# Tidying of names in the delta and FFN stages: unused handles dropped and a per-step fill-count constant renamed

A Trainium2 kernel in raw Bass, reviewed for correctness before it was run.

## The reference

~~~python
import numpy as np
import jax
import jax.numpy as jnp
def _softmax(x, axis=-1):
    return jax.nn.softmax(x, axis=axis)
def _gelu(x):
    return jax.nn.gelu(x, approximate=True)
def _silu(x):
    return jax.nn.silu(x)
def _sigmoid(x):
    return jax.nn.sigmoid(x)
def _layernorm(x, axis=-1, eps=1e-05):
    m = jnp.mean(x, axis=axis, keepdims=True)
    v = jnp.var(x, axis=axis, keepdims=True)
    return (x - m) / jnp.sqrt(v + eps)
def _scatter_add(tgt, idx, src, axis=0):
    return tgt.at[idx].add(src)
def _segment_sum(src, seg, n):
    return jax.ops.segment_sum(src, seg, n)
kernel_name = 'mk_seq_postln_d1_jaxref_r4_667b9b'
def setup_inputs(seed: int=0):
    np.random.seed(seed)
    _w = jnp.asarray
    def _L0_attn_setup():
        import jax, jax.numpy as jnp
        import numpy as np
        from jax.scipy.linalg import solve_triangular
        B, L, D, H = (1, 512, 256, 4)
        DK = DV = D // H
        CONV = 4
        FIR_S, FIR_M, FIR_L = (3, 15, 63)
        CHUNK = 32
        def _l2norm(x):
            return x * jax.lax.rsqrt(jnp.sum(x * x, -1, keepdims=True) + 1e-06)
        def _short_conv(x, w):
            K = w.shape[-1]
            l = x.shape[1]
            xp = jnp.pad(x, ((0, 0), (K - 1, 0), (0, 0)))
            y = sum((xp[:, j:j + l, :] * w[:, j] for j in range(K)))
            return jax.nn.silu(y)
        def _fir(x, filt):
            b, l, h, d = x.shape
            K = filt.shape[-1]
            xf = jnp.transpose(x.reshape(b, l, h * d), (0, 2, 1))
            y = jax.lax.conv_general_dilated(xf, filt.reshape(h * d, 1, K), (1,), [(K - 1, 0)], feature_group_count=h * d)
            return jnp.transpose(y, (0, 2, 1)).reshape(b, l, h, d)
        def _delta_rule_chunkwise(q, k, v, beta):
            b, h, Lq, dk = q.shape
            c = CHUNK
            n = Lq // c
            q = _l2norm(q)
            k = _l2norm(k)
            v = v * beta[..., None]
            kb = k * beta[..., None]
            rs = lambda t: t.reshape(b, h, n, c, t.shape[-1])
            qc, kc, vc, kbc = (rs(q), rs(k), rs(v), rs(kb))
            tri_strict = jnp.tril(jnp.ones((c, c), bool), -1)
            A = jnp.where(tri_strict, -(kbc @ jnp.swapaxes(kc, -1, -2)), 0.0)
            eye = jnp.eye(c, dtype=q.dtype)
            M = eye - A
            T = solve_triangular(M, jnp.broadcast_to(eye, M.shape), lower=True)
            u = T @ vc
            w = T @ kbc
            causal = jnp.tril(jnp.ones((c, c), bool))
            def step(S, inp):
                q_i, k_i, u_i, w_i = inp
                attn = jnp.where(causal, q_i @ jnp.swapaxes(k_i, -1, -2), 0.0)
                u_adj = u_i - w_i @ S
                o_i = q_i @ S + attn @ u_adj
                return (S + jnp.swapaxes(k_i, -1, -2) @ u_adj, o_i)
            S0 = jnp.zeros((b, h, dk, v.shape[-1]), q.dtype)
            mv = lambda t: jnp.moveaxis(t, 2, 0)
            _, o = jax.lax.scan(step, S0, (mv(qc), mv(kc), mv(u), mv(w)))
            return jnp.moveaxis(o, 0, 2).reshape(b, h, Lq, -1)
        def _rmsnorm(x, w, eps=1e-05):
            return x * jax.lax.rsqrt(jnp.mean(x * x, -1, keepdims=True) + eps) * w
        key = jax.random.key(seed)
        ks = jax.random.split(key, 16)
        wn = lambda k, shape, s: jax.random.normal(k, shape, jnp.float32) * s
        def fir_init(k, K):
            f = jnp.zeros((H, DV, K), jnp.float32).at[..., -1].set(1.0)
            return f + wn(k, (H, DV, K), 0.01)
        return {'hidden_states': jax.random.normal(ks[0], (B, L, D), jnp.float32), 'Wq': wn(ks[1], (D, D), 0.02), 'Wk': wn(ks[2], (D, D), 0.02), 'Wv': wn(ks[3], (D, D), 0.02), 'Wb': wn(ks[4], (H, D), 0.02), 'conv_q': wn(ks[5], (D, CONV), 0.1), 'conv_k': wn(ks[6], (D, CONV), 0.1), 'conv_v': wn(ks[7], (D, CONV), 0.1), 'fir_s': fir_init(ks[8], FIR_S), 'fir_m': fir_init(ks[9], FIR_M), 'fir_l': fir_init(ks[10], FIR_L), 'gate_w': wn(ks[11], (H, 5, D), 1.0 / np.sqrt(D)), 'gate_b': jnp.zeros((H, 5), jnp.float32), 'log_temp': jnp.zeros((H, 1), jnp.float32), 'eps_param': jnp.full((H, 1), 0.02, jnp.float32), 'norm_w': jnp.ones((DV,), jnp.float32), 'Wo': wn(ks[12], (D, D), 0.02)}
    _L0_attn_in = _L0_attn_setup()
    def _L0_ffn_setup():
        import jax, jax.numpy as jnp
        import numpy as np
        D_IN, D_HID = (256, 1024)
        def _ternary(key, shape):
            return jax.random.randint(key, shape, -1, 2).astype(jnp.float32)
        def _tlin(x, w, s):
            return jnp.einsum('bsi,oi->bso', x, w) * s
        key = jax.random.key(seed)
        ks = jax.random.split(key, 12)
        inv = lambda fan: 1.0 / np.sqrt(fan).astype(np.float32)
        return {'x': jax.random.normal(ks[0], (4, 512, D_IN), dtype=jnp.float32), 'w1_w': _ternary(ks[1], (D_HID, D_IN)), 'w1_s': jax.random.uniform(ks[2], (D_HID,), dtype=jnp.float32) * inv(D_IN), 'w2_w': _ternary(ks[3], (D_HID, D_IN)), 'w2_s': jax.random.uniform(ks[4], (D_HID,), dtype=jnp.float32) * inv(D_IN), 'h1_w': _ternary(ks[5], (D_HID, D_HID)), 'h1_s': jax.random.uniform(ks[6], (D_HID,), dtype=jnp.float32) * inv(D_HID), 'h2_w': _ternary(ks[7], (D_HID, D_HID)), 'h2_s': jax.random.uniform(ks[8], (D_HID,), dtype=jnp.float32) * inv(D_HID), 'w3_w': _ternary(ks[9], (D_IN, D_HID)), 'w3_s': jax.random.uniform(ks[10], (D_IN,), dtype=jnp.float32) * inv(D_HID)}
    _L0_ffn_in = _L0_ffn_setup()
    _d = {'L0_attn_hidden_states': _L0_attn_in['hidden_states'], 'L0_attn_Wq': _L0_attn_in['Wq'], 'L0_attn_Wk': _L0_attn_in['Wk'], 'L0_attn_Wv': _L0_attn_in['Wv'], 'L0_attn_Wb': _L0_attn_in['Wb'], 'L0_attn_conv_q': _L0_attn_in['conv_q'], 'L0_attn_conv_k': _L0_attn_in['conv_k'], 'L0_attn_conv_v': _L0_attn_in['conv_v'], 'L0_attn_fir_s': _L0_attn_in['fir_s'], 'L0_attn_fir_m': _L0_attn_in['fir_m'], 'L0_attn_fir_l': _L0_attn_in['fir_l'], 'L0_attn_gate_w': _L0_attn_in['gate_w'], 'L0_attn_gate_b': _L0_attn_in['gate_b'], 'L0_attn_log_temp': _L0_attn_in['log_temp'], 'L0_attn_eps_param': _L0_attn_in['eps_param'], 'L0_attn_norm_w': _L0_attn_in['norm_w'], 'L0_attn_Wo': _L0_attn_in['Wo'], 'L0_ffn_w1_w': _L0_ffn_in['w1_w'], 'L0_ffn_w1_s': _L0_ffn_in['w1_s'], 'L0_ffn_w2_w': _L0_ffn_in['w2_w'], 'L0_ffn_w2_s': _L0_ffn_in['w2_s'], 'L0_ffn_h1_w': _L0_ffn_in['h1_w'], 'L0_ffn_h1_s': _L0_ffn_in['h1_s'], 'L0_ffn_h2_w': _L0_ffn_in['h2_w'], 'L0_ffn_h2_s': _L0_ffn_in['h2_s'], 'L0_ffn_w3_w': _L0_ffn_in['w3_w'], 'L0_ffn_w3_s': _L0_ffn_in['w3_s']}
    _x0 = _d['L0_attn_hidden_states']
    _d['L0_attn_hidden_states'] = jax.random.normal(jax.random.fold_in(jax.random.key(seed), 1), (4, 2048, 256), dtype=_x0.dtype)
    del _x0
    return _d
def reference(L0_attn_hidden_states, L0_attn_Wq, L0_attn_Wk, L0_attn_Wv, L0_attn_Wb, L0_attn_conv_q, L0_attn_conv_k, L0_attn_conv_v, L0_attn_fir_s, L0_attn_fir_m, L0_attn_fir_l, L0_attn_gate_w, L0_attn_gate_b, L0_attn_log_temp, L0_attn_eps_param, L0_attn_norm_w, L0_attn_Wo, L0_ffn_w1_w, L0_ffn_w1_s, L0_ffn_w2_w, L0_ffn_w2_s, L0_ffn_h1_w, L0_ffn_h1_s, L0_ffn_h2_w, L0_ffn_h2_s, L0_ffn_w3_w, L0_ffn_w3_s):
    def _L0_attn_ref(hidden_states, Wq, Wk, Wv, Wb, conv_q, conv_k, conv_v, fir_s, fir_m, fir_l, gate_w, gate_b, log_temp, eps_param, norm_w, Wo):
        import jax, jax.numpy as jnp
        import numpy as np
        from jax.scipy.linalg import solve_triangular
        B, L, D, H = (1, 512, 256, 4)
        DK = DV = D // H
        CONV = 4
        FIR_S, FIR_M, FIR_L = (3, 15, 63)
        CHUNK = 32
        def _l2norm(x):
            return x * jax.lax.rsqrt(jnp.sum(x * x, -1, keepdims=True) + 1e-06)
        def _short_conv(x, w):
            K = w.shape[-1]
            l = x.shape[1]
            xp = jnp.pad(x, ((0, 0), (K - 1, 0), (0, 0)))
            y = sum((xp[:, j:j + l, :] * w[:, j] for j in range(K)))
            return jax.nn.silu(y)
        def _fir(x, filt):
            b, l, h, d = x.shape
            K = filt.shape[-1]
            xf = jnp.transpose(x.reshape(b, l, h * d), (0, 2, 1))
            y = jax.lax.conv_general_dilated(xf, filt.reshape(h * d, 1, K), (1,), [(K - 1, 0)], feature_group_count=h * d)
            return jnp.transpose(y, (0, 2, 1)).reshape(b, l, h, d)
        def _delta_rule_chunkwise(q, k, v, beta):
            b, h, Lq, dk = q.shape
            c = CHUNK
            n = Lq // c
            q = _l2norm(q)
            k = _l2norm(k)
            v = v * beta[..., None]
            kb = k * beta[..., None]
            rs = lambda t: t.reshape(b, h, n, c, t.shape[-1])
            qc, kc, vc, kbc = (rs(q), rs(k), rs(v), rs(kb))
            tri_strict = jnp.tril(jnp.ones((c, c), bool), -1)
            A = jnp.where(tri_strict, -(kbc @ jnp.swapaxes(kc, -1, -2)), 0.0)
            eye = jnp.eye(c, dtype=q.dtype)
            M = eye - A
            T = solve_triangular(M, jnp.broadcast_to(eye, M.shape), lower=True)
            u = T @ vc
            w = T @ kbc
            causal = jnp.tril(jnp.ones((c, c), bool))
            def step(S, inp):
                q_i, k_i, u_i, w_i = inp
                attn = jnp.where(causal, q_i @ jnp.swapaxes(k_i, -1, -2), 0.0)
                u_adj = u_i - w_i @ S
                o_i = q_i @ S + attn @ u_adj
                return (S + jnp.swapaxes(k_i, -1, -2) @ u_adj, o_i)
            S0 = jnp.zeros((b, h, dk, v.shape[-1]), q.dtype)
            mv = lambda t: jnp.moveaxis(t, 2, 0)
            _, o = jax.lax.scan(step, S0, (mv(qc), mv(kc), mv(u), mv(w)))
            return jnp.moveaxis(o, 0, 2).reshape(b, h, Lq, -1)
        def _rmsnorm(x, w, eps=1e-05):
            return x * jax.lax.rsqrt(jnp.mean(x * x, -1, keepdims=True) + eps) * w
        b, l, d = hidden_states.shape
        q = _short_conv(hidden_states @ Wq.T, conv_q).reshape(b, l, H, DK)
        k = _short_conv(hidden_states @ Wk.T, conv_k).reshape(b, l, H, DK)
        v_direct = _short_conv(hidden_states @ Wv.T, conv_v).reshape(b, l, H, DV)
        beta = jax.nn.sigmoid(hidden_states @ Wb.T)
        tp = lambda t: jnp.transpose(t, (0, 2, 1, 3))
        delta_out = tp(_delta_rule_chunkwise(tp(q), tp(k), tp(v_direct), jnp.transpose(beta, (0, 2, 1))))
        local_s = _fir(v_direct, fir_s)
        local_m = _fir(v_direct, fir_m)
        local_l = _fir(v_direct, fir_l)
        logits = jnp.einsum('bld,hpd->blhp', hidden_states, gate_w) + gate_b
        temp = jnp.exp(log_temp).reshape(1, 1, H, 1)
        probs = jax.nn.softmax(logits / temp, -1)
        eps = jnp.clip(eps_param, 0.0, 0.2).reshape(1, 1, H, 1)
        probs = probs * (1.0 - 5.0 * eps) + eps
        o = probs[..., 0:1] * local_s + probs[..., 1:2] * local_m + probs[..., 2:3] * local_l + probs[..., 3:4] * delta_out + probs[..., 4:5] * v_direct
        o = _rmsnorm(o, norm_w)
        return o.reshape(b, l, H * DV) @ Wo.T
    def _L0_ffn_ref(x, w1_w, w1_s, w2_w, w2_s, h1_w, h1_s, h2_w, h2_s, w3_w, w3_s):
        import jax, jax.numpy as jnp
        import numpy as np
        D_IN, D_HID = (256, 1024)
        def _ternary(key, shape):
            return jax.random.randint(key, shape, -1, 2).astype(jnp.float32)
        def _tlin(x, w, s):
            return jnp.einsum('bsi,oi->bso', x, w) * s
        h = jax.nn.silu(_tlin(x, w1_w, w1_s)) * _tlin(x, w2_w, w2_s)
        h = jax.nn.gelu(_tlin(h, h1_w, h1_s), approximate=False)
        h = jax.nn.gelu(_tlin(h, h2_w, h2_s), approximate=False)
        return _tlin(h, w3_w, w3_s)
    x = L0_attn_hidden_states
    x = _layernorm(x + _L0_attn_ref(x, L0_attn_Wq, L0_attn_Wk, L0_attn_Wv, L0_attn_Wb, L0_attn_conv_q, L0_attn_conv_k, L0_attn_conv_v, L0_attn_fir_s, L0_attn_fir_m, L0_attn_fir_l, L0_attn_gate_w, L0_attn_gate_b, L0_attn_log_temp, L0_attn_eps_param, L0_attn_norm_w, L0_attn_Wo), axis=-1)
    x = _layernorm(x + _L0_ffn_ref(x, L0_ffn_w1_w, L0_ffn_w1_s, L0_ffn_w2_w, L0_ffn_w2_s, L0_ffn_h1_w, L0_ffn_h1_s, L0_ffn_h2_w, L0_ffn_h2_s, L0_ffn_w3_w, L0_ffn_w3_s), axis=-1)
    return x
_drawn_inputs = setup_inputs
def setup_inputs(seed=0):
    import zlib
    import numpy as np
    out = dict(_drawn_inputs(seed))
    spreads = {'L0_attn_gate_b': (0.0, 0.721),
     'L0_attn_log_temp': (0.0, 0.8),
     'L0_attn_eps_param': (0.019999999552965164, 0.6),
     'L0_attn_norm_w': (1.0, 0.2)}
    factors = {'L0_attn_Wb': 4.478,
     'L0_ffn_w1_w': 8.0,
     'L0_ffn_w1_s': 8.0,
     'L0_ffn_w2_w': 8.0,
     'L0_ffn_w2_s': 8.0,
     'L0_ffn_h1_w': 8.0,
     'L0_ffn_h1_s': 8.0,
     'L0_ffn_h2_w': 8.0,
     'L0_ffn_h2_s': 8.0,
     'L0_ffn_w3_w': 8.0,
     'L0_ffn_w3_s': 8.0}
    for name, (base, spread) in spreads.items():
        noise = np.random.default_rng([zlib.crc32(name.encode()), seed]).standard_normal(out[name].shape)
        drawn = base * np.exp(spread * noise) if base else spread * noise
        out[name] = jnp.asarray(drawn.astype(out[name].dtype))
    for name, factor in factors.items():
        out[name] = (out[name] * factor).astype(out[name].dtype)
    return out
~~~

## The kernel before

This version passed the check below.

Parts that the change does not touch are left out, as marked.

~~~python
import concourse.bass as bass
from concourse import mybir
from contextlib import ExitStack
f32 = mybir.dt.float32
f32r = mybir.dt.float32r
i32 = mybir.dt.int32
ALU = mybir.AluOpType
ACT = mybir.ActivationFunctionType
AX = mybir.AxisListType
P = 128
BATCH, SEQ, D, HEADS = 4, 2048, 256, 4
DK = D // HEADS
KT = D // P
STEPS = SEQ // P
TOK = BATCH * P
CONV = 4
HALO = CONV - 1
XW = P + HALO
FIRS = (3, 15, 63)
NF = len(FIRS)
WIN = 64
FIRPAD = 3 * WIN
FCH = 8
CH = 32
NQ = P // CH
BH = BATCH * KT
NS = 2 * BH
GRP = STEPS * NS
SLOTS = GRP * NQ // P
BLOCK_PARTS = ((0, STEPS // 2), (STEPS // 2, 3 * STEPS // 4), (3 * STEPS // 4, STEPS))
HID = 1024
HT = HID // P
NGATE = HEADS * 5
NRAW = NGATE + HEADS + HEADS
LN_EPS = 1e-5
L2_EPS = 1e-6
C_ID, C_OFF, C_ATT, C_ONE, C_SEL, C_END = 0, P, 2 * P, 3 * P, 3 * P + CH, 3 * P + CH + 2
W1, W2, H1, H2, W3 = 0, KT * HID, 2 * KT * HID, 2 * KT * HID + HT * HID, 2 * KT * HID + 2 * HT * HID
W_END = W3 + HT * D
class Stage:
    def __init__(self, nc, sems):
        self.nc, self.ctx, self.sems = nc, ExitStack(), sems
    def sb(self, name, shape, dt=f32):
        return self.ctx.enter_context(self.nc.sbuf_tensor(name, shape, dt))
    def ps(self, name, shape):
        return self.ctx.enter_context(self.nc.psum_tensor(name, shape, f32))
    def sem(self, name):
        return self.sems.enter_context(self.nc.semaphore(name))
    def pair(self, name):
        return [self.sem(f"{name}{i}") for i in range(2)]
def row(ap, t):
    names = [f"a{i}" for i in range(len(ap.shape) - 1)]
    return ap[bass.ds(t, 1)].rearrange(f"o {names[0]} {' '.join(names[1:])} -> {names[0]} (o {names[1]}) {' '.join(names[2:])}")
def bcast(ap, n):
# ... lines 55 to 64 left out
def project(nc, sems, io, keep):
    st = Stage(nc, sems)
    with st.ctx:
# ... lines 68 to 97 left out
        NL = 4
        CB = 3 * KT
# ... lines 100 to 346 left out
def weights_fir(nc, sems, io, keep):
    st = Stage(nc, sems)
    with st.ctx:
# ... lines 350 to 370 left out
        NT = STEPS * BATCH
        NG = DK // FCH
        lgf = lg[:, :, :, :].rearrange("p t h f -> p (t h) f")
        turned_inv = prod[:, :].rearrange("p (s c i) -> p s c i", c=CH, i=CH)
        FIRST = [(WIN + 1 - k) // 16 * 16 for k in FIRS]
        NSUB = GRP // P
        HALF = NG // 2
        NWIN = 3 * BATCH
        EARLY = 3 * CH // 4
# ... lines 380 to 392 left out
        with nc.Block() as block:
# ... lines 394 to 474 left out
            def _(act):
                nc.scalar.activation(itemp[:, :], prm[:, NGATE:NGATE + HEADS], ACT.Exp, scale=-1.0).then_inc(exps, 1)
                nc.scalar.activation(beta[:, :, :], raw[:, :, NGATE:NGATE + HEADS], ACT.Exp, scale=-1.0).then_inc(exps, 1)
                blocks_in(act, io, keep, len(BLOCK_PARTS) - 1)
                act.wait_ge(to_exp, 1)
                nc.scalar.activation(lgf, lgf, ACT.Exp).then_inc(exps, 1)
# ... lines 481 to 503 left out
            def _(dve):
# ... lines 505 to 541 left out
                nc.vector.tensor_tensor(scales[:, 1, :, :].rearrange("p t (b h) -> p (t b) h", b=BATCH), rq[:, :, :],
                                        pw[:, :, 3, :].rearrange("p h t -> p t h"), ALU.mult)
                dve.wait_ge(tri_in, 16 * NQ * len(BLOCK_PARTS))
                dve.wait_ge(tables_out, 1)
                for i in range(1, CH):
# ... lines 547 to 566 left out
            def _(pool):
                for i in range(2):
                    nc.gpsimd.memset(toe[i][:, :, :, :], 0.0).then_inc(toe_zero, 1)
                pool.wait_ge(tri_in, 16 * NQ * len(BLOCK_PARTS))
                for i in range(CH - 1):
                    last = nc.gpsimd.memset(tri[:, :, i, i + 1:CH], 0.0)
# ... lines 573 to 592 left out
def delta(nc, sems, io, keep):
    st = Stage(nc, sems)
    with st.ctx:
# ... lines 596 to 600 left out
        ln_eps = st.sb("ln_eps", [P, BATCH])
        qk = [st.sb(f"qk{i}", [P, 2 * KT, TOK]) for i in range(2)]
        ktok = [st.sb(f"kt{i}", [P, BATCH, D]) for i in range(2)]
        vtok = [st.sb(f"vt{i}", [P, HEADS, BATCH, DK]) for i in range(2)]
        xres = [st.sb(f"xres{i}", [P, BATCH, D]) for i in range(2)]
        mix = [st.sb(f"mix{i}", [P, BATCH, D]) for i in range(2)]
        ddiag = [st.sb(f"ddiag{i}", [P, NS, P]) for i in range(2)]
        tdiag = [st.sb(f"tdiag{i}", [P, NS, P]) for i in range(2)]
        lt = st.sb("lt", [P, NS, P])
        nmat = st.sb("nmat", [P, NS, P])
        r1 = st.sb("r1", [P, NS, P])
        r2 = st.sb("r2", [P, NS, P])
        tt = [st.sb(f"tt{i}", [P, NS, P]) for i in range(2)]
        att = [st.sb(f"att{i}", [P, NS, P]) for i in range(2)]
        v2 = [st.sb(f"v2{i}", [P, NS, DK]) for i in range(2)]
        x0 = st.sb("x0", [P, BH, 2, DK])
        us = st.sb("us", [P, BH, 2, DK])
        S = st.sb("S", [P, BH, 2, DK])
        o = st.sb("o", [P, BH, 2, DK])
        osq = st.sb("osq", [P, BH, 2, DK])
        ss = st.sb("ss", [P, NS])
        oT = st.sb("oT", [P, KT, TOK])
        y = [st.sb(f"y{i}", [P, BATCH, D]) for i in range(2)]
        stats = st.sb("stats", [P, BATCH, 6])
        mv = st.sb("mv", [P, BATCH, 2])
        rstd = st.sb("rstd", [P, BATCH])
        R = [st.ps(f"R{i}", [P, 4, P]) for i in range(4)]
        X = [st.ps(f"X{i}", [P, BH // 2, 2, DK]) for i in range(2)]
        Y = [st.ps(f"Y{i}", [P, BH // 2, 2, DK]) for i in range(2)]
        SI = Y[0][:, :, :, :].rearrange("p s r d -> p (s r) d")
        const, scales = keep["const"], keep["scales"]
        ident = const[:, C_ID:C_ID + P]
        REGION = {kind: (slice(0, P - n * CH), slice(n * CH, P)) for n, kind in enumerate("ABC", 1)}
        att_mask = const[:, C_ATT:C_ATT + P]
        def rounds(pre, tail):
            n, q, a, b, c = ([(kind, g, "act" if kind in "NAB" else "dve") for g in range(4)] for kind in "NQABC")
            t, w = ([(kind, g, "act" if kind == "T" else "dve") for g in range(2)] for kind in "TW")
            return (n if pre else []) + (t if tail else []) + (w if tail else []) + (q + a + b + c if pre else [])
        PRE, FULL, LAST = rounds(True, False), rounds(True, True), rounds(False, True)
        def used(seq, engine, n=None):
            return sum(e == engine for _, _, e in seq[:n])
        power_set, par_in, wo_done, s_zero, d_zero, edges_done = (
            st.sem(f"p3_{n}") for n in ("power_set", "par_in", "wo_done", "s_zero", "d_zero", "edges_done"))
        qk_in, kt_in, vt_in, x_in, mix_in, d_in = (st.pair(f"p3_{n}_in") for n in ("qk", "kt", "vt", "x", "mix", "d"))
        round_ready, dve_out, act_out = st.sem("p3_round_ready"), st.sem("p3_dve_out"), st.sem("p3_act_out")
        x_ready, x_done, y_ready, u_done = (st.sem(f"p3_{n}") for n in ("x_ready", "x_done", "y_ready", "u_done"))
        o_ready, s_ready, s_done, o_done = (st.sem(f"p3_{n}") for n in ("o_ready", "s_ready", "s_done", "o_done"))
        v2_done, direct_done, prep_done = st.sem("p3_v2_done"), st.sem("p3_direct_done"), st.sem("p3_prep_done")
        mixed, sq_done, ss_done, rs_done, on_done, st_done, pool_link = (
            st.sem(f"p3_{n}") for n in ("mixed", "sq_done", "ss_done", "rs_done", "on_done", "st_done", "pool_link"))
        y_done, var_done, rstd_done, x1_done = (st.sem(f"p3_{n}") for n in ("y_done", "var_done", "rstd_done", "x1_done"))
        x1_stored = st.pair("p3_x1_stored")
        lt_in, second_in, lt_moved, t_zero, r_zero, terms_in = (
            st.sem(f"p3_{n}") for n in ("lt_in", "second_in", "lt_moved", "t_zero", "r_zero", "terms_in"))
        NPRE, NFULL = len(PRE), len(FULL)
        MID = STEPS - 2
        def base(t, seq_count):
            pre, full = seq_count(PRE), seq_count(FULL)
            return (t - 1) * full + 2 * pre if isinstance(t, int) else t * full + (2 * pre - full)
        def dve_base(t):
            return base(t, lambda s: used(s, "dve"))
        def act_base(t):
            return base(t, lambda s: used(s, "act"))
        with nc.Block() as block:
            @block.sync
            def _(sp):
                def load(t, p):
                    sp.wait_ge(d_zero, 1 + p)
                    sp.wait_ge(t_zero, 1 + p)
                    for q in range(NQ):
                        part = slice(q * CH, q * CH + CH)
                        sp.dma_start(ddiag[p][part, :, part], io["d_s"][bass.ds(t * NS, NS), q].rearrange("s i j -> i s j")).then_inc(d_in[p], 16)
                        sp.dma_start(tdiag[p][part, :, part], io["t_s"][bass.ds(t * NS, NS), q].rearrange("s i j -> i s j")).then_inc(d_in[p], 16)
                    sp.dma_start(qk[p][:, :, :], row(io["qk_s"], t)).then_inc(qk_in[p], 16)
                    sp.dma_start(vtok[p][:, :, :, :].rearrange("p h b d -> p h (b d)"),
                                 io["v_s"][:, :, bass.ds(t + 1, 1), :, :].rearrange("h p o b d -> p h (o b d)")).then_inc(vt_in[p], 16)
                    sp.dma_start(ktok[p][:, :, :], row(io["k_s"], t)).then_inc(kt_in[p], 16)
                def load_mix(t, p):
                    for e in range(2):
                        sp.dma_start(mix[p][e * WIN:e * WIN + WIN, :, :].rearrange("m b (u d) -> m (b u) d", d=DK // 2),
                                     io["mix_s"][e, bass.ds(t, 1), :, :, :, :].rearrange("o b u m d -> m (o b u) d")
                                     ).then_inc(mix_in[p], 16)
                def load_x(t, p):
                    sp.dma_start(xres[p][:, :, :], io["x"][:, bass.ds(t * P, P), :].rearrange("b p d -> p b d")).then_inc(x_in[p], 16)
                def load_kk(t, dst, sem):
                    sp.dma_start(dst[:, :, :], io["kk_s"][:, bass.ds(t * NS, NS), :]).then_inc(sem, 16)
                def next_loads(t, p):
                    sp.wait_ge(s_ready, t + 1)
                    load_kk(t + 2, lt, lt_in)
                    load(t + 2, p)
                    sp.wait_ge(mixed, t + 1)
                    load_mix(t + 2, p)
                def store(t, p):
                    sp.wait_ge(x1_done, t + 1)
                    sp.dma_start(row(io["x1_s"], t), y[p][:, :, :]).then_inc(x1_stored[p], 16)
                load_kk(0, lt, lt_in)
                for t in range(2):
                    load(t, t)
                    load_mix(t, t)
                    load_x(t, t)
                    if t == 0:
                        sp.dma_start(wo_raw[:, :, :], io["w_o"]).then_inc(par_in, 16)
                        sp.dma_start(norm_w[:, :], io["norm_w"]).then_inc(par_in, 16)
                        load_kk(1, att[1], second_in)
                next_loads(0, 0)
# ... lines 706 to 721 left out
            def _(pe):
# ... lines 723 to 818 left out
                def step(t, p, n, nn, seq, dve0, act0, last_c):
# ... lines 820 to 828 left out
                    run("QABC", *rest)
                run("NQABC", PRE, 0, 0, 0, 0, 0, 0)
                d, a = used(PRE, "dve"), used(PRE, "act")
                step(0, 0, 0, 0, PRE, d, a, d)
                pe.wait_ge(wo_done, 1)
                with pe.Fori(0, MID // 2) as i:
                    for j in range(2):
                        t = i * 2 + 1 + j
                        step(t, 1 - j, i + j, i + 1, FULL, dve_base(t), act_base(t), dve_base(t))
                t = STEPS - 1
                step(t, 1, t // 2, 0, LAST, dve_base(t), act_base(t), dve_base(t))
# ... lines 840 to 859 left out
            def round_base(t):
                return base(t, len)
            @block.scalar
            def _(act):
# ... lines 864 to 877 left out
                def step(t, p, seq, round0, pre, tail):
# ... lines 879 to 889 left out
                    if pre:
                        copy_rounds("A", seq, round0)
                        copy_rounds("B", seq, round0)
                copy_rounds("N", PRE, 0)
                act.wait_ge(d_zero, 4)
                act.wait_ge(r_zero, 2)
                copy_rounds("A", PRE, 0)
                copy_rounds("B", PRE, 0)
                edges(0, 0)
                step(0, 1, PRE, NPRE, True, False)
                with act.Fori(0, MID // 2) as i:
                    for j in range(2):
                        t = i * 2 + 1 + j
                        step(t, j, FULL, round_base(t), True, True)
                t = STEPS - 1
                step(t, 0, LAST, round_base(t), False, True)
                copy_rounds("T", LAST, round_base(t) + len(LAST))
            @block.vector
            def _(dve):
# ... lines 909 to 981 left out
                def spread_sum(t):
                    dve.wait_ge(par_in, 32)
                    dve.wait_ge(st_done, t + 1)
                    for b in range(BATCH):
                        last = nc.vector.bn_aggr(mv[:, b, :], stats[:, b, :])
                    last.then_inc(var_done, 1)
                def layer_norm(t, p):
                    dve.wait_ge(rstd_done, t + 1)
                    for b in range(BATCH):
                        last = nc.vector.tensor_scalar(y[p][:, b, :], y[p][:, b, :], mv[:, b, 0:1], rstd[:, b:b + 1],
                                                       ALU.subtract, ALU.mult)
                    last.then_inc(x1_done, 1)
                def step(t, p, ntail, seq, round0, dve0, act0, pre, tail):
                    right_side(t, p)
# ... lines 996 to 1016 left out
                for kind in "QABC":
                    if kind in "AB":
                        if kind == "A":
                            dve.wait_ge(d_zero, 4)
                        add_term(kind, PRE, 0, 0, 0)
                    else:
                        evacuate(kind, PRE, 0, 0, 0)
                    if kind == "C":
                        dve.wait_ge(par_in, 32)
                        nc.vector.tensor_scalar(wo[:, :, :], wo_raw[:, :, :], norm_w[:, 0:1], None, ALU.mult).then_inc(wo_done, 1)
                    if kind == "A":
                        dve.wait_ge(act_out, 4)
                        dve.wait_ge(second_in, 16)
                        nc.vector.tensor_copy(lt[:, :, :], att[1][:, :, :]).then_inc(lt_moved, 1)
                step(0, 0, 0, PRE, NPRE, used(PRE, "dve"), used(PRE, "act"), True, False)
                with dve.Fori(0, MID // 2) as i:
                    for j in range(2):
                        t = i * 2 + 1 + j
                        step(t, 1 - j, i, FULL, round_base(t), dve_base(t), act_base(t), True, True)
                t = STEPS - 1
                step(t, 1, (t - 1) // 2, LAST, round_base(t), dve_base(t), act_base(t), False, True)
                residual(t, 1, t // 2, LAST, round_base(t) + len(LAST))
                spread(t, 1, dve_base(t) + 2 * used(LAST, "dve"))
                spread_sum(t)
                layer_norm(t, 1)
            @block.gpsimd
            def _(pool):
# ... lines 1044 to 1067 left out
                def tail(t, links):
                    pool.wait_ge(var_done, t + 1)
                    nc.gpsimd.tensor_tensor(rstd[:, :], mv[:, :, 1:2].rearrange("p b o -> p (b o)"), ln_eps[:, :],
                                            ALU.add).then_inc(pool_link, 1)
                    pool.wait_ge(pool_link, links)
                    nc.gpsimd.tensor_tensor(rstd[:, :], rstd[:, :], power[:, 0:BATCH], ALU.pow).then_inc(rstd_done, 1)
                prep(0, 0, 0)
                prep(1, 1, 0)
# ... lines 1076 to 1087 left out
def round_weights(nc, sems, io, wr, flag, total):
    st = Stage(nc, sems)
    with st.ctx:
        CW = 2048
        NCH = W_END // CW
        NRAWS = 4
# ... lines 1094 to 1122 left out
                nc.vector.tensor_reduce(most[:, :], worst[:, :], AX.X, ALU.add).then_inc(most_done, 1)
            @block.tensor
            def _(pe):
                pe.wait_ge(most_done, 1)
                nc.tensor.matmul(total, most[:, :], ones[:, :], start=True, stop=True).then_inc(total_ready, 1)
            @block.scalar
            def _(act):
                for c in range(NCH):
                    act.wait_ge(raw_in[c % NRAWS], 16 * (c // NRAWS) + 16)
                    nc.scalar.activation(wr[:, c * CW:c * CW + CW], raw[c % NRAWS][:, :], ACT.Copy).then_inc(rounded, 1)
                act.wait_ge(total_ready, 1)
                nc.scalar.activation(flag[:, :], total, ACT.Copy).then_inc(flag_done, 1)
def ffn(nc, sems, io, keep):
    outer = Stage(nc, sems)
    with outer.ctx:
        flag = outer.sb("flag", [1, 1])
        scol = outer.sb("scol", [P, 4 * HT])
        srow = outer.sb("srow", [P, D])
        power = outer.sb("power5", [P, BATCH])
        ln_eps = outer.sb("ln_eps5", [P, BATCH])
        x1 = [outer.sb(f"x1{i}", [P, BATCH, D]) for i in range(2)]
        z = [outer.sb(f"z{i}", [P, BATCH, D]) for i in range(2)]
        gate = [outer.sb(f"gate{i}", [P, TOK]) for i in range(2)]
        stats = outer.sb("stats5", [P, BATCH, 6])
        mv = outer.sb("mv5", [P, BATCH, 2])
        rstd = outer.sb("rstd5", [P, BATCH])
        B = [outer.ps(f"B{i}", [P, TOK]) for i in range(4)]
        O = outer.ps("O", [P, BATCH, D])
        T = outer.ps("T", [P, KT, TOK])
        ident = keep["const"][:, C_ID:C_ID + P]
        fast = Stage(nc, sems)
        with fast.ctx:
            wr = fast.sb("wr", [P, W_END], f32r)
            round_weights(nc, sems, io, wr, flag, B[0][0:1, 0:1])
            xh, xl = fast.sb("xh", [P, KT, TOK], f32r), fast.sb("xl", [P, KT, TOK], f32r)
            sets = [[fast.sb(f"act{i}{n}", [P, HT, TOK], f32r) for n in "hl"] for i in range(2)]
            yb = [fast.sb(f"yb{i}", [P, TOK]) for i in range(3)]
        slow = Stage(nc, sems)
        with slow.ctx:
            wblk = [slow.sb(f"wblk{i}", [P, HT, P]) for i in range(2)]
            xf = slow.sb("xf", [P, KT, TOK])
            full = [slow.sb(f"full{i}", [P, HT, TOK]) for i in range(2)]
        par_in, power_set = outer.sem("p5_par_in"), outer.sem("p5_power_set")
        x_in, out_stored, w_in = outer.pair("p5_x_in"), outer.pair("p5_out_stored"), outer.pair("p5_w_in")
        (tr_ready, xh_done, x_split, bank_ready, gate_done, f_ready, hi_done, lo_done, o_ready, o_free, z_done,
         st_done, var_done, rs_link, rstd_done, out_done, blk_used) = (outer.sem(f"p5_{n}") for n in (
             "tr_ready", "xh_done", "x_split", "bank_ready", "gate_done", "f_ready", "hi_done", "lo_done", "o_ready",
             "o_free", "z_done", "st_done", "var_done", "rs_link", "rstd_done", "out_done", "blk_used"))
        BLOCKS = 3 * HT
        F0 = 4
        SLOTS_T = 4 * HT
        WBLOCKS = 3 * HT + KT
        def either(eng, emit):
            inexact = eng.value_load(io["flag_s"].bitcast(i32), min_val=0, max_val=2 ** 31 - 1)
            with eng.If(inexact != 0):
                emit(True)
            with eng.Else():
                emit(False)
        with nc.Block() as block:
            @block.sync
            def _(sp):
                sp.dma_start(scol[:, :], io["scol"]).then_inc(par_in, 16)
                src = io["srow"]
                sp.dma_start(srow[:, :], bass.AP(tensor=src.tensor, offset=0, ap=[[0, P], [1, D]])).then_inc(par_in, 16)
                def load(t, p):
                    sp.dma_start(x1[p][:, :, :], row(io["x1_s"], t)).then_inc(x_in[p], 16)
                def store(t, p):
                    sp.wait_ge(out_done, t + 1)
                    sp.dma_start(io["out"][:, bass.ds(t * P, P), :].rearrange("b p d -> p b d"), z[p][:, :, :]).then_inc(out_stored[p], 16)
                def stream(t):
                    w = io["ffn_w"]
                    for n in range(WBLOCKS):
                        sp.wait_ge(blk_used, t * WBLOCKS + n + 1)
                        if n < HT:
                            for j, base in enumerate((W1, W2)):
                                sp.dma_start(wblk[n % 2][:, j * KT:j * KT + KT, :],
                                             w[:, base:base + KT * HID].rearrange("p (k m) -> p k m", k=KT)[:, :, n * P:n * P + P]
                                             ).then_inc(w_in[n % 2], 16)
                        else:
                            base, width, m = ((H1, HID, n - HT) if n < 2 * HT else (H2, HID, n - 2 * HT) if n < 3 * HT
                                              else (W3, D, n - 3 * HT))
                            sp.dma_start(wblk[n % 2][:, :, :], w[:, base:base + HT * width].rearrange("p (k m) -> p k m", k=HT)[:, :, m * P:m * P + P]
                                         ).then_inc(w_in[n % 2], 16)
                def emit(general):
                    if general:
                        stream(0)
                    with sp.Fori(0, STEPS // 2 - 1) as i:
                        for p in range(2):
                            if general:
                                stream(i * 2 + p + 1)
                            store(i * 2 + p, p)
                            load(i * 2 + p + 2, p)
                    if general:
                        stream(STEPS - 1)
                    for p in range(2):
                        store(STEPS - 2 + p, p)
                load(0, 0)
                load(1, 1)
                either(sp, emit)
                for p in range(2):
                    sp.wait_ge(out_stored[p], 8 * STEPS + 16)
            @block.tensor
            def _(pe):
# ... lines 1226 to 1231 left out
                def layers(t, general):
# ... lines 1233 to 1242 left out
                    for layer in range(3):
                        kts = HT if layer else KT
                        for m in range(HT):
# ... lines 1246 to 1248 left out
                            for j in range(1 if layer else 2):
                                slot = 2 * m + j if layer == 0 else (layer + 1) * HT + m
                                if layer == 0:
                                    pe.wait_ge(f_ready, F0 + t * BLOCKS + (m - 1 if m >= 2 else 2 * m - 2))
# ... lines 1253 to 1257 left out
                                for k in range(kts):
# ... lines 1259 to 1263 left out
                                    for i, part in enumerate(parts):
                                        last = nc.tensor.matmul(B[slot % 4][:, :], w, part, start=(k == 0 and i == 0),
                                                                stop=(k == kts - 1 and i == len(parts) - 1))
                                last.then_inc(bank_ready, 1)
                            if general:
                                pe.drain().then_inc(blk_used, 1)
                def last_layer(t, general):
                    pe.wait_ge(o_free, t + 1)
                    if general:
                        pe.wait_ge(f_ready, F0 + t * BLOCKS + BLOCKS)
                        per = HT + HT + KT // 2
                        for half in range(KT):
                            n = 3 * HT + half
                            pe.wait_ge(w_in[n % 2], t * (16 * per) + 16 * (HT + (n - HT) // 2 + 1))
                            for b in range(BATCH):
                                for k in range(HT):
                                    last = nc.tensor.matmul(O[:, b, half * P:half * P + P], full[0][:, k, b * P:b * P + P],
                                                            wblk[n % 2][:, k, :], start=(k == 0), stop=(k == HT - 1))
                            pe.drain().then_inc(blk_used, 1)
                    else:
                        for first in range(2):
                            for k in range(HT):
                                if first == 0:
                                    pe.wait_ge(lo_done, t * BLOCKS + 2 * HT + k + 1)
                                for i in range(2):
                                    for b in (first, first + 2):
                                        last = nc.tensor.matmul(O[:, b, :], sets[0][i][:, k, b * P:b * P + P],
                                                                wr[:, W3 + k * D:W3 + k * D + D], start=(k == 0 and i == 0),
                                                                stop=(k == HT - 1 and i == 1))
                    last.then_inc(o_ready, 1) if not general else pe.drain().then_inc(o_ready, 1)
                def emit(general):
                    with pe.Fori(0, STEPS // 2 - 1) as i:
                        for p in range(2):
                            layers(i * 2 + p, general)
                            turn(1 - p, i + p)
                            last_layer(i * 2 + p, general)
                    layers(STEPS - 2, general)
                    turn(1, STEPS // 2 - 1)
                    last_layer(STEPS - 2, general)
                    layers(STEPS - 1, general)
                    last_layer(STEPS - 1, general)
                turn(0, 0)
                either(pe, emit)
            @block.scalar
            def _(act):
                act.wait_ge(par_in, 32)
                def split(t, general):
                    act.wait_ge(tr_ready, t + 1)
                    nc.scalar.activation((xf if general else xh)[:, :, :], T[:, :, :], ACT.Copy).then_inc(x_split if general else xh_done, 1)
                def high(t, m):
                    act.wait_ge(f_ready, F0 + t * BLOCKS + m + 1)
                    nc.scalar.activation(sets[0][0][:, m, :], yb[m % 3][:, :], ACT.Copy).then_inc(hi_done, 1)
                def layers(t, general):
                    for m in range(HT):
                        act.wait_ge(bank_ready, t * SLOTS_T + 2 * m + 1)
                        act.wait_ge(f_ready, F0 + t * BLOCKS + (m - 1 if m >= 2 else 2 * m - 2))
                        nc.scalar.activation(gate[m % 2][:, :], B[2 * m % 4][:, :], ACT.Silu, scale=scol[:, m:m + 1]).then_inc(gate_done, 1)
                        if not general and m:
                            high(t, m - 1)
                    if not general:
                        high(t, HT - 1)
                    for layer in (1, 2):
                        for m in range(HT):
                            slot = (layer + 1) * HT + m
                            n = layer * HT + m
                            act.wait_ge(bank_ready, t * SLOTS_T + slot + 1)
                            if not general:
                                act.wait_ge(lo_done, t * BLOCKS + n - 2)
                            dst = full[layer % 2][:, m, :] if general else yb[n % 3][:, :]
                            last = nc.scalar.activation(dst, B[slot % 4][:, :], ACT.Gelu, scale=scol[:, slot:slot + 1])
                            if not general:
                                last = nc.scalar.activation(sets[layer % 2][0][:, m, :], B[slot % 4][:, :], ACT.Gelu,
                                                            scale=scol[:, slot:slot + 1])
                            last.then_inc(f_ready, 1)
                def emit(general):
                    split(0, general)
                    with act.Fori(0, STEPS - 1) as t:
                        layers(t, general)
                        split(t + 1, general)
                    layers(STEPS - 1, general)
                either(act, emit)
            @block.vector
            def _(dve):
                dve.wait_ge(par_in, 32)
                dve.sem_inc(f_ready, F0)
                dve.sem_inc(o_free, 1)
                dve.sem_inc(blk_used, 2)
                for p in range(2):
                    dve.sem_inc(out_stored[p], 16)
                def split(t):
                    dve.wait_ge(xh_done, t + 1)
                    nc.vector.tensor_tensor(xl[:, :, :], T[:, :, :], xh[:, :, :].bitcast(f32), ALU.subtract).then_inc(x_split, 1)
                def low(t, n, s, m):
                    if n < HT:
                        dve.wait_ge(hi_done, t * HT + n + 1)
                    else:
                        dve.wait_ge(f_ready, F0 + t * BLOCKS + n + 1)
                    nc.vector.tensor_tensor(sets[s][1][:, m, :], yb[n % 3][:, :], sets[s][0][:, m, :].bitcast(f32),
                                            ALU.subtract).then_inc(lo_done, 1)
                def layers(t, general, after_first):
                    for m in range(HT):
                        dve.wait_ge(gate_done, t * HT + m + 1)
                        dve.wait_ge(bank_ready, t * SLOTS_T + 2 * m + 2)
                        if not general and m >= 3:
                            dve.wait_ge(lo_done, t * BLOCKS + m - 2)
                        dst = full[0][:, m, :] if general else yb[m % 3][:, :]
                        nc.vector.scalar_tensor_tensor(out=dst, in0=B[(2 * m + 1) % 4][:, :], scalar=scol[:, HT + m:HT + m + 1],
                                                       in1=gate[m % 2][:, :], op0=ALU.mult, op1=ALU.mult).then_inc(f_ready, 1)
                        if not general and m:
                            low(t, m - 1, 0, m - 1)
                    if not general:
                        low(t, HT - 1, 0, HT - 1)
                    for layer in (1, 2):
                        for m in range(HT):
                            if not general:
                                low(t, layer * HT + m, layer % 2, m)
                            if layer == 1 and m < len(after_first):
                                after_first[m]()
                    if not general:
                        dve.wait_ge(lo_done, t * BLOCKS + BLOCKS)
                def tail(t, p, n):
                    def scale():
                        dve.wait_ge(o_ready, t + 1)
                        dve.wait_ge(out_stored[p], n * 16 + 16)
                        nc.vector.tensor_tensor(z[p][:, :, :], O[:, :, :], bcast_mid(srow[:, :], BATCH), ALU.mult).then_inc(o_free, 1)
                    def residual():
                        dve.wait_ge(o_free, t + 2)
                        nc.vector.tensor_tensor(z[p][:, :, :], z[p][:, :, :], x1[p][:, :, :], ALU.add).then_inc(z_done, 1)
                    def spread():
                        dve.wait_ge(z_done, t + 1)
                        for b in range(BATCH):
                            last = nc.vector.bn_stats(stats[:, b, :], z[p][:, b, :])
                        last.then_inc(st_done, 1)
                    def spread_sum():
                        dve.wait_ge(par_in, 32)
                        dve.wait_ge(st_done, t + 1)
                        for b in range(BATCH):
                            last = nc.vector.bn_aggr(mv[:, b, :], stats[:, b, :])
                        last.then_inc(var_done, 1)
                    def layer_norm():
                        dve.wait_ge(rstd_done, t + 1)
                        for b in range(BATCH):
                            last = nc.vector.tensor_scalar(z[p][:, b, :], z[p][:, b, :], mv[:, b, 0:1], rstd[:, b:b + 1],
                                                           ALU.subtract, ALU.mult)
                        last.then_inc(out_done, 1)
                    return [scale, residual, spread, spread_sum, layer_norm]
                def emit(general):
                    if not general:
                        split(0)
                    layers(0, general, [])
                    if not general:
                        split(1)
                    with dve.Fori(0, STEPS // 2 - 1) as i:
# ... lines 1417 to 1426 left out
            def _(pool):
# ... lines 1428 to 1430 left out
                def tail(t):
                    pool.wait_ge(var_done, t + 1)
                    nc.gpsimd.tensor_tensor(rstd[:, :], mv[:, :, 1:2].rearrange("p b o -> p (b o)"), ln_eps[:, :],
                                            ALU.add).then_inc(rs_link, 1)
                    pool.wait_ge(rs_link, t + 1)
                    nc.gpsimd.tensor_tensor(rstd[:, :], rstd[:, :], power[:, :], ALU.pow).then_inc(rstd_done, 1)
                def emit(general):
                    with pool.Fori(0, STEPS) as t:
# ... lines 1439 to 1490 left out
SCRATCH = {
# ... lines 1492 to 1502 left out
def kernel(**inputs):
# ... lines 1504 to 1508 left out
    io = {k[3:]: nc.dram_tensor(k, v.shape, f32, kind="ExternalInput").ap() for k, v in arrays.items()}
    for k, shape in SCRATCH.items():
        io[k] = nc.dram_tensor(k, shape, f32).ap()
    io["out"] = nc.dram_tensor("out", (BATCH, SEQ, D), f32, kind="ExternalOutput").ap()
# ... lines 1513 to 1516 left out
~~~

## The change

The edit cleans up the bookkeeping of two stages without altering the schedule. In `delta` it drops the semaphore `y_done` and the constant `NFULL`, whose roles are covered by the `dve_out` round counts and by `base(t, len)`. In `ffn` it renames `SLOTS_T` to `FILLS`, so that the constant says what it counts: PSUM bank fills per step. The emitted instructions are meant to stay the same, apart from one semaphore fewer.

~~~diff
--- before.py
+++ after.py
@@ -647,13 +647,13 @@
         o_ready, s_ready, s_done, o_done = (st.sem(f"p3_{n}") for n in ("o_ready", "s_ready", "s_done", "o_done"))
         v2_done, direct_done, prep_done = st.sem("p3_v2_done"), st.sem("p3_direct_done"), st.sem("p3_prep_done")
         mixed, sq_done, ss_done, rs_done, on_done, st_done, pool_link = (
             st.sem(f"p3_{n}") for n in ("mixed", "sq_done", "ss_done", "rs_done", "on_done", "st_done", "pool_link"))
-        y_done, var_done, rstd_done, x1_done = (st.sem(f"p3_{n}") for n in ("y_done", "var_done", "rstd_done", "x1_done"))
+        var_done, rstd_done, x1_done = (st.sem(f"p3_{n}") for n in ("var_done", "rstd_done", "x1_done"))
         x1_stored = st.pair("p3_x1_stored")
         lt_in, second_in, lt_moved, t_zero, r_zero, terms_in = (
             st.sem(f"p3_{n}") for n in ("lt_in", "second_in", "lt_moved", "t_zero", "r_zero", "terms_in"))
-        NPRE, NFULL = len(PRE), len(FULL)
+        NPRE = len(PRE)
         MID = STEPS - 2
         def base(t, seq_count):
             pre, full = seq_count(PRE), seq_count(FULL)
             return (t - 1) * full + 2 * pre if isinstance(t, int) else t * full + (2 * pre - full)
@@ -1169,9 +1169,9 @@
              "tr_ready", "xh_done", "x_split", "bank_ready", "gate_done", "f_ready", "hi_done", "lo_done", "o_ready",
              "o_free", "z_done", "st_done", "var_done", "rs_link", "rstd_done", "out_done", "blk_used"))
         BLOCKS = 3 * HT
         F0 = 4
-        SLOTS_T = 4 * HT
+        FILLS = 4 * HT
         WBLOCKS = 3 * HT + KT
         def either(eng, emit):
             inexact = eng.value_load(io["flag_s"].bitcast(i32), min_val=0, max_val=2 ** 31 - 1)
             with eng.If(inexact != 0):
@@ -1314,9 +1314,9 @@
                     act.wait_ge(f_ready, F0 + t * BLOCKS + m + 1)
                     nc.scalar.activation(sets[0][0][:, m, :], yb[m % 3][:, :], ACT.Copy).then_inc(hi_done, 1)
                 def layers(t, general):
                     for m in range(HT):
-                        act.wait_ge(bank_ready, t * SLOTS_T + 2 * m + 1)
+                        act.wait_ge(bank_ready, t * FILLS + 2 * m + 1)
                         act.wait_ge(f_ready, F0 + t * BLOCKS + (m - 1 if m >= 2 else 2 * m - 2))
                         nc.scalar.activation(gate[m % 2][:, :], B[2 * m % 4][:, :], ACT.Silu, scale=scol[:, m:m + 1]).then_inc(gate_done, 1)
                         if not general and m:
                             high(t, m - 1)
@@ -1325,9 +1325,9 @@
                     for layer in (1, 2):
                         for m in range(HT):
                             slot = (layer + 1) * HT + m
                             n = layer * HT + m
-                            act.wait_ge(bank_ready, t * SLOTS_T + slot + 1)
+                            act.wait_ge(bank_ready, t * FILLS + slot + 1)
                             if not general:
                                 act.wait_ge(lo_done, t * BLOCKS + n - 2)
                             dst = full[layer % 2][:, m, :] if general else yb[n % 3][:, :]
                             last = nc.scalar.activation(dst, B[slot % 4][:, :], ACT.Gelu, scale=scol[:, slot:slot + 1])
@@ -1362,9 +1362,9 @@
                                             ALU.subtract).then_inc(lo_done, 1)
                 def layers(t, general, after_first):
                     for m in range(HT):
                         dve.wait_ge(gate_done, t * HT + m + 1)
-                        dve.wait_ge(bank_ready, t * SLOTS_T + 2 * m + 2)
+                        dve.wait_ge(bank_ready, t * FILLS + 2 * m + 2)
                         if not general and m >= 3:
                             dve.wait_ge(lo_done, t * BLOCKS + m - 2)
                         dst = full[0][:, m, :] if general else yb[m % 3][:, :]
                         nc.vector.scalar_tensor_tensor(out=dst, in0=B[(2 * m + 1) % 4][:, :], scalar=scol[:, HT + m:HT + m + 1],
~~~

## The check

The check is the build for the chip, then a run in the instruction-level simulator with its race detector on. The run must end, and the outputs must be finite and agree with the reference within bounds. The ways it can end:

A. it passes
B. a data race: two accesses to the same memory (SBUF, PSUM or DRAM) that nothing orders, a PSUM bank conflict among them
C. a semaphore race: a wait that different increments can meet, or an increment or clear that is not ordered with a wait and can change what the wait sees
D. deadlock or hang: instructions wait on each other for ever, whether the build finds the cycle, the simulator stops, or the run times out
E. NaN or inf turns up in an output or on the way
F. wrong values: finite, but they differ from the reference by more than the check allows
G. a read of memory that was never written or still holds another tile's data, or an access out of bounds
H. the build refuses the kernel: no space, an operand or instruction that the hardware rules do not allow, or a check of the builder such as low-precision accumulation
I. the chip stops the program with an error

## The review, before the run

The diff moves no instruction, buffer or wait threshold. The real risks are a name still used somewhere, a wrong tuple unpacking, a changed count, or an ordering that the removed semaphore used to provide.

**Removal of `y_done`.** The new line unpacks `var_done, rstd_done, x1_done` from a generator over three names, so the arity matches. The question is whether `y_done` ordered the write of `y[p]` before `bn_stats` reads it. VectorE needs a wait or an explicit drain for a same-engine read after write, since by the Trainium skill's VectorE page program order alone does not make it safe, so losing such an edge would be a race.

The last step shows what does this job: `residual(t, 1, t // 2, LAST, round_base(t) + len(LAST))` and then `spread(t, 1, dve_base(t) + 2 * used(LAST, "dve"))`. `LAST` holds two T rounds on ACT and two W rounds on DVE, so `used(LAST, "dve")` is 2. Step 15 emits two W rounds for step 14, and the closing `residual` emits two more. The threshold `dve_base(15) + 4` is exactly the `dve_out` value after both.

The edge from residual to spread therefore appears to run through `dve_out`. The later edges use semaphores that are kept:
- `st_done` orders `bn_stats` before `bn_aggr`.
- `var_done` orders `bn_aggr` before the pool tail.
- `rstd_done` orders the pool tail before `layer_norm`.
- `x1_done` orders `layer_norm` before the store.

No shown line waits on or increments `y_done`. A wait left in place would be a Python NameError, not a silent race.

**Removal of `NFULL`.** Round offsets come from `round_base(t)`, which calls `base(t, len)` and computes `len(FULL)` itself. `NPRE` is kept and is still used in `step(0, 1, PRE, NPRE, True, False)` and in DVE's `step(0, 0, 0, PRE, NPRE, ...)`. The PE side passes `dve_base` and `act_base`, and no shown call takes `NFULL`.

**Rename to `FILLS`.** The value is still `4 * HT` = 32. PE's `last.then_inc(bank_ready, 1)` sits inside the `j` loop. Layer 0 gives 8 × 2 = 16 increments, and layers 1 and 2 give 8 each, so a step gives 32.

The largest waits within a step are:
- ACT, layer 0: `2 * m + 1` reaches 15.
- DVE, layer 0: `2 * m + 2` reaches 16.
- ACT, layers 1 and 2: `slot + 1` reaches 3·8 + 7 + 1 = 32.

Over 16 steps the last wait is 15·32 + 32 = 512, equal to the total of increments. All three visible consumers are renamed, and `t` is either a Python int or a loop value exactly as before. `FILLS` collides with no shown name: the module constant is `FIRS`, and the bank expressions use `slot % 4`.

**Semaphore allocation.** One fewer semaphore is taken from the shared `sems` stack, so later ones may receive different numbers. Shown code refers to them only by handle, and capacity pressure falls.

**Memory and PSUM.** No `sb` or `ps` call changes, so addresses and bank sharing (`SI` over `Y[0]`, `B[slot % 4]`, `O`, `T`) stay as in the version that passed. Ring depths are unchanged: `yb` at 3, `gate` at 2, `z` at 2.

**Numerics and initialisation.** Operands, dtypes, the f32r split and both `either` branches are untouched, and no write is removed.

**Least trusted place.** The omitted bodies could still hold an old name: DVE's `residual`, `spread` and `step` in `delta`, PE's `run`, and parts of the `ffn` PE and DVE blocks. PE produces `bank_ready`, so it has no evident need for the per-step constant. The `dve_out` count explains `spread` without `y_done`. A miss would stop the trace of the kernel, which falls under H.

Chances: A 0.95, B 0.01, C 0.005, D 0.005, E 0.002, F 0.005, G 0.003, H 0.018, I 0.002.

Forecast: A.

## The result

The version passed the check.

## Which parts matter

Each of these was run through the same check:

- the change without its part at lines 651 to 651 (from `y_done, var_done, rstd_done, x1_done = (st.sem(f"p3_{n}") for n in ("y`) of the kernel before: passed the check

## Why

The change holds because it alters which names exist and leaves the visible counts and accesses alone. There are three parts.

**`y_done`.** The new line binds three targets, `var_done, rstd_done, x1_done`, from a generator over three names. The risk was that this semaphore ordered the write of `y[p]` before `bn_stats` reads it. The Trainium skill's VectorE page says that program order alone does not make such a same-engine read safe.

The visible threshold shows another counter in that place: `spread(t, 1, dve_base(t) + 2 * used(LAST, "dve"))`.
- `PRE` gives DVE four Q and four C rounds, which is 8. `FULL` adds two W rounds, which makes 10. `LAST` gives 2.
- `dve_base(15)` is 14·10 + 2·8 = 156, so the threshold is 160.
- The sum over the kernel is 8 for the prologue, 8 for step 0, 14·10 for the loop, 2 for the last step and 2 for the closing `residual`, again 160.

That the threshold is a wait on `dve_out` is read from this arithmetic, because the bodies are among the omitted lines. The later links keep `st_done`, `var_done`, `rstd_done` and `x1_done`.

The runs decide whether the line matters. The version without `y_done` passed, and so did the change with only that line restored. The semaphore's presence or absence, and any shift of later semaphore numbers, makes no difference to the check. A use of `y_done` left in traced code would have stopped the build with a name error.

**`NFULL`.** Round offsets come from `return base(t, len)`, which takes `len(FULL)` inside `base`. With `PRE` at 20 rounds and `FULL` at 24, `round_base(15)` is 14·24 + 40 = 376 without the constant. The passing build shows that no traced line needed it.

**`FILLS`.** The value stays `4 * HT` = 32. PE increments `bank_ready` 16 times in layer 0 and 8 times in each of layers 1 and 2, which is 32 per step and 512 over 16 steps. The last ACT wait is 15·32 + 31 + 1 = 512.

Small slips that would have broken it (not run):
- One consumer left as `SLOTS_T` would be a name error at the build.
- Four names against three targets would fail on unpacking.
- A constant of `3 * HT` = 24 would make ACT wait for 25 at step 1, `m` = 0. Step 0 has already raised the counter to 32, so the Silu could read `B[0]` before its new fill.

The removal of `NFULL` and the rename were not run apart from each other. The value of the flag read in `either` is not printed, so which FFN branch executed in the check is not settled. Both use the same `FILLS` arithmetic.

## On a chip

The visible ordering the rename touches rests on semaphore increments attached to the matmuls themselves; the Trainium skill's PSUM page says such updates fire on completion, so nothing shown gives this edit a new hazard on silicon. No chip run is shown, and the `either` branch not taken in the simulator would be untested there.

## The review in hindsight

The forecast was right. Two steps decided it. One was the test of whether `y_done` carried the order from `residual` to `spread`, answered with "The threshold `dve_base(15) + 4` is exactly the `dve_out` value after both." The other was the count of 32 increments of `bank_ready` per step against waits that end at 512.

The remark that a wait left in place "would be a Python NameError, not a silent race" sorted the remaining risk correctly: an omitted use could only fail under H, and the build then showed there was none in traced code. The run with the `y_done` line restored also passed, which agrees with reading it as an unused handle.

One sentence is loose. "Operands, dtypes, the f32r split and both `either` branches are untouched" passes over the fact that the three renamed waits sit in `layers`, which both branches emit. Their values are unchanged, so the conclusion stands.

## What to carry to other kernels

When a semaphore is deleted, find which other counter orders the accesses it might have guarded, and check that counter's threshold against the total of its increments at that point. A same-engine read after write on VectorE still needs such an edge. When a constant in wait thresholds is renamed, recompute its value and check every consumer against the producer's increments per trip.
